# Start-up constant loads split into two groups with their waits moved to first use, and reordered loads in the second pass

A Trainium2 kernel in raw Bass, reviewed for correctness before it was run.

## The reference

~~~python
import numpy as np
import jax
import jax.numpy as jnp
def _softmax(x, axis=-1):
    return jax.nn.softmax(x, axis=axis)
def _gelu(x):
    return jax.nn.gelu(x, approximate=True)
def _silu(x):
    return jax.nn.silu(x)
def _sigmoid(x):
    return jax.nn.sigmoid(x)
def _layernorm(x, axis=-1, eps=1e-05):
    m = jnp.mean(x, axis=axis, keepdims=True)
    v = jnp.var(x, axis=axis, keepdims=True)
    return (x - m) / jnp.sqrt(v + eps)
def _scatter_add(tgt, idx, src, axis=0):
    return tgt.at[idx].add(src)
def _segment_sum(src, seg, n):
    return jax.ops.segment_sum(src, seg, n)
kernel_name = 'mk_decoder_postln_d1_seqx_r2_0c94f0'
def setup_inputs(seed: int=0):
    np.random.seed(seed)
    _w = jnp.asarray
    def _rec_inputs():
        import jax
        import jax.numpy as jnp
        _rk = jax.random.key(seed)
        x = -0.0003929 + 0.9999 * jax.random.normal(jax.random.fold_in(_rk, 1), (8, 1024, 512), jnp.float32)
        _lenS = 1024 - jax.random.randint(jax.random.fold_in(_rk, 7), (8,), 0, max(1, 1024 // 4) + 1, jnp.int32)
        _lenS2 = 64 - jax.random.randint(jax.random.fold_in(_rk, 8), (8,), 0, max(1, 64 // 4) + 1, jnp.int32)
        _ctx_2048P = jax.random.normal(jax.random.fold_in(_rk, 11), (8, 16, 1024), jnp.float32)
        _ctx_2048c = jax.random.dirichlet(jax.random.fold_in(_rk, 511), 0.3 * jnp.ones((16,), jnp.float32), (8, 64))
        _ctx_2048t = jnp.einsum('bsk,bkd->bsd', _ctx_2048c, _ctx_2048P)
        _ctx_2048t = _ctx_2048t * jax.lax.rsqrt(jnp.mean(jnp.square(_ctx_2048t)) + 1e-12) * 0.953939
        ctx_2048 = 4.13588e-05 + 0.999923 * (_ctx_2048t + 0.3 * jax.random.normal(jax.random.fold_in(_rk, 611), (8, 64, 1024), jnp.float32))
        _validS = jnp.arange(1024)[None, :] < _lenS[:, None]
        _validS2 = jnp.arange(64)[None, :] < _lenS2[:, None]
        _causal = jnp.tril(jnp.ones((1024, 1024), dtype=bool))
        mask_BxS2_if0 = jnp.where(jnp.ones((8, 64), dtype=bool), 4, 0).astype(jnp.int32)
        return (x, ctx_2048, mask_BxS2_if0)
    x, ctx_2048, mask_BxS2_if0 = _rec_inputs()
    def _L0_attn_setup():
        import jax, jax.numpy as jnp
        import numpy as np
        import math
        D_MODEL = 512
        N_HEAD = 16
        D_HEAD = D_MODEL // N_HEAD
        D_KMAP = 128
        B, L = (4, 2048)
        def _fourier_kernel(x, proj_mat):
            p = jnp.einsum('blhd,dm->blhm', x, proj_mat) / math.sqrt(D_HEAD)
            return jnp.concatenate([jnp.cos(p), jnp.sin(p)], axis=-1) / math.sqrt(D_KMAP)
        key = jax.random.key(seed)
        ks = jax.random.split(key, 10)
        s = 1.0 / math.sqrt(D_MODEL)
        inp = {'x': jax.random.normal(ks[0], (B, L, D_MODEL), dtype=jnp.float32), 'proj_mat': jax.random.normal(ks[1], (D_HEAD, D_KMAP), dtype=jnp.float32), 'Wq': jax.random.uniform(ks[2], (D_MODEL, D_MODEL), minval=-s, maxval=s), 'bq': jax.random.uniform(ks[3], (D_MODEL,), minval=-s, maxval=s), 'Wk': jax.random.uniform(ks[4], (D_MODEL, D_MODEL), minval=-s, maxval=s), 'bk': jax.random.uniform(ks[5], (D_MODEL,), minval=-s, maxval=s), 'Wv': jax.random.uniform(ks[6], (D_MODEL, D_MODEL), minval=-s, maxval=s), 'bv': jax.random.uniform(ks[7], (D_MODEL,), minval=-s, maxval=s), 'Wo': jax.random.uniform(ks[8], (D_MODEL, D_MODEL), minval=-s, maxval=s), 'bo': jax.random.uniform(ks[9], (D_MODEL,), minval=-s, maxval=s)}
        return inp
    _L0_attn_all = _L0_attn_setup()
    _L0_attn_in = {k: v for k, v in _L0_attn_all.items() if k in ('proj_mat', 'Wq', 'bq', 'Wk', 'bk', 'Wv', 'bv', 'Wo', 'bo')}
    del _L0_attn_all
    def _L0_xattn_setup():
        import jax, jax.numpy as jnp
        import numpy as np
        B, L, P = (4, 2048, 512)
        D_MODEL = 512
        D_GLOBAL = 1024
        HEADDIM = 32
        EPSILON = 0.001
        RMS_EPS = 1e-05
        def rmsnorm(x, g, eps=RMS_EPS):
            var = jnp.mean(jnp.square(x), axis=-1, keepdims=True)
            return x * jax.lax.rsqrt(var + eps) * g
        def _hnet_depool(h, h_patch_full, patch_lens):
            h_patch = h_patch_full[..., :D_MODEL]
            bsz, plen = (h_patch.shape[0], h_patch.shape[1])
            seqlen = h.shape[1]
            logp = jnp.full((bsz, plen), -EPSILON, dtype=jnp.float32)
            bidx = jnp.cumsum(patch_lens, axis=1) - 1
            boundary_mask = jnp.zeros((bsz, seqlen), dtype=jnp.int32)
            boundary_mask = boundary_mask.at[jnp.arange(bsz)[:, None], bidx].set(1)
            dt = (-jnp.log(-jnp.expm1(logp))).astype(h_patch.dtype)
            x = h_patch / dt[..., None]
            n_heads = D_MODEL // HEADDIM
            A = -jnp.ones((n_heads,), dtype=jnp.float32)
            bcoef = jnp.exp(logp).astype(h_patch.dtype)
            x4 = x.reshape(bsz, plen, n_heads, HEADDIM)
            a = jnp.exp(dt[:, :, None] * A[None, None, :])
            u = (dt * bcoef)[:, :, None, None] * x4
            a_b = jnp.broadcast_to(a[..., None], u.shape)
            def comb(lft, rgt):
                aL, uL = lft
                aR, uR = rgt
                return (aL * aR, uL * aR + uR)
            _, s = jax.lax.associative_scan(comb, (a_b, u), axis=1)
            depool = s.reshape(bsz, plen, D_MODEL)
            plug = jnp.clip(jnp.cumsum(boundary_mask, axis=1) - 1, 0, plen - 1)
            depool_out = depool[jnp.arange(bsz)[:, None], plug]
            return depool_out + h
        key = jax.random.key(seed)
        k1, k2, k3, k4 = jax.random.split(key, 4)
        embeds = jax.random.normal(k1, (B, L, D_MODEL), dtype=jnp.float32)
        patch_embeds = jax.random.normal(k2, (B, P, D_GLOBAL), dtype=jnp.float32)
        patch_lens = jnp.full((B, P), L // P, dtype=jnp.int64)
        W_in = jax.random.normal(k3, (D_MODEL, D_MODEL), dtype=jnp.float32) * 0.02
        b_in = jnp.zeros((D_MODEL,), dtype=jnp.float32)
        g_res = jnp.ones((D_MODEL,), dtype=jnp.float32)
        g_init = jnp.ones((D_GLOBAL,), dtype=jnp.float32)
        return {'embeds': embeds, 'patch_embeds': patch_embeds, 'patch_lens': patch_lens, 'W_in': W_in, 'b_in': b_in, 'g_res': g_res, 'g_init': g_init}
    _L0_xattn_all = _L0_xattn_setup()
    _L0_xattn_in = {k: v for k, v in _L0_xattn_all.items() if k in ('W_in', 'b_in', 'g_res', 'g_init')}
    del _L0_xattn_all
    def _L0_ffn_setup():
        import jax, jax.numpy as jnp
        import numpy as np
        BLOCK_SIZE = 32
        FP6_E2M3_MAX = 7.5
        def _build_fp6_e2m3_grid():
            vals = set()
            for bits in range(64):
                s = bits >> 5 & 1
                e = bits >> 3 & 3
                m = bits & 7
                v = m / 8.0 if e == 0 else (1.0 + m / 8.0) * 2.0 ** (e - 1)
                vals.add(-v if s else v)
            return np.array(sorted(vals), dtype=np.float32)
        _GRID = jnp.asarray(_build_fp6_e2m3_grid())
        def _nearest_on_grid(x, grid):
            idx = jnp.clip(jnp.searchsorted(grid, x), 0, grid.shape[0] - 1)
            idx_lo = jnp.maximum(idx - 1, 0)
            v_hi = grid[idx]
            v_lo = grid[idx_lo]
            return jnp.where(jnp.abs(x - v_lo) <= jnp.abs(x - v_hi), v_lo, v_hi)
        def _mx_quantize(t, eps=1e-30):
            rows, K = t.shape
            blocks = t.reshape(rows, K // BLOCK_SIZE, BLOCK_SIZE)
            scales = jnp.maximum(jnp.max(jnp.abs(blocks), axis=-1) / FP6_E2M3_MAX, eps)
            q = _nearest_on_grid(blocks / scales[..., None], _GRID)
            return (q, scales)
        key = jax.random.key(seed)
        k1, k2, k3 = jax.random.split(key, 3)
        x = jax.random.normal(k1, (8, 4096, 512), dtype=jnp.float32)
        weight = jax.random.normal(k2, (512, 512), dtype=jnp.float32) * 0.02
        bias = jax.random.normal(k3, (512,), dtype=jnp.float32) * 0.02
        return {'x': x, 'weight': weight, 'bias': bias}
    _L0_ffn_all = _L0_ffn_setup()
    _L0_ffn_in = {k: v for k, v in _L0_ffn_all.items() if k in ('weight', 'bias')}
    del _L0_ffn_all
    return {'x': x, 'ctx_2048': ctx_2048, 'mask_BxS2_if0': mask_BxS2_if0, 'L0_attn_proj_mat': _L0_attn_in['proj_mat'], 'L0_attn_Wq': _L0_attn_in['Wq'], 'L0_attn_bq': _L0_attn_in['bq'], 'L0_attn_Wk': _L0_attn_in['Wk'], 'L0_attn_bk': _L0_attn_in['bk'], 'L0_attn_Wv': _L0_attn_in['Wv'], 'L0_attn_bv': _L0_attn_in['bv'], 'L0_attn_Wo': _L0_attn_in['Wo'], 'L0_attn_bo': _L0_attn_in['bo'], 'L0_xattn_W_in': _L0_xattn_in['W_in'], 'L0_xattn_b_in': _L0_xattn_in['b_in'], 'L0_xattn_g_res': _L0_xattn_in['g_res'], 'L0_xattn_g_init': _L0_xattn_in['g_init'], 'L0_ffn_weight': _L0_ffn_in['weight'], 'L0_ffn_bias': _L0_ffn_in['bias']}
def reference(x, ctx_2048, mask_BxS2_if0, L0_attn_proj_mat, L0_attn_Wq, L0_attn_bq, L0_attn_Wk, L0_attn_bk, L0_attn_Wv, L0_attn_bv, L0_attn_Wo, L0_attn_bo, L0_xattn_W_in, L0_xattn_b_in, L0_xattn_g_res, L0_xattn_g_init, L0_ffn_weight, L0_ffn_bias):
    import jax
    import jax.numpy as jnp
    def _L0_attn_ref(x, proj_mat, Wq, bq, Wk, bk, Wv, bv, Wo, bo):
        import jax, jax.numpy as jnp
        import numpy as np
        import math
        D_MODEL = 512
        N_HEAD = 16
        D_HEAD = D_MODEL // N_HEAD
        D_KMAP = 128
        B, L = (4, 2048)
        def _fourier_kernel(x, proj_mat):
            p = jnp.einsum('blhd,dm->blhm', x, proj_mat) / math.sqrt(D_HEAD)
            return jnp.concatenate([jnp.cos(p), jnp.sin(p)], axis=-1) / math.sqrt(D_KMAP)
        Bv, Lv, _ = x.shape
        q = (x @ Wq.T + bq).reshape(Bv, Lv, N_HEAD, D_HEAD)
        k = (x @ Wk.T + bk).reshape(Bv, Lv, N_HEAD, D_HEAD)
        v = (x @ Wv.T + bv).reshape(Bv, Lv, N_HEAD, D_HEAD)
        q_prime = _fourier_kernel(q, proj_mat)
        k_prime = _fourier_kernel(k, proj_mat)
        kv = jnp.einsum('blhm,blhd->bhmd', k_prime, v)
        out = jnp.einsum('blhm,bhmd->blhd', q_prime, kv)
        out = out.reshape(Bv, Lv, D_MODEL)
        return out @ Wo.T + bo
    def _L0_xattn_ref(embeds, patch_embeds, patch_lens, W_in, b_in, g_res, g_init):
        import jax, jax.numpy as jnp
        import numpy as np
        B, L, P = (4, 2048, 512)
        D_MODEL = 512
        D_GLOBAL = 1024
        HEADDIM = 32
        EPSILON = 0.001
        RMS_EPS = 1e-05
        def rmsnorm(x, g, eps=RMS_EPS):
            var = jnp.mean(jnp.square(x), axis=-1, keepdims=True)
            return x * jax.lax.rsqrt(var + eps) * g
        def _hnet_depool(h, h_patch_full, patch_lens):
            h_patch = h_patch_full[..., :D_MODEL]
            bsz, plen = (h_patch.shape[0], h_patch.shape[1])
            seqlen = h.shape[1]
            logp = jnp.full((bsz, plen), -EPSILON, dtype=jnp.float32)
            bidx = jnp.cumsum(patch_lens, axis=1) - 1
            boundary_mask = jnp.zeros((bsz, seqlen), dtype=jnp.int32)
            boundary_mask = boundary_mask.at[jnp.arange(bsz)[:, None], bidx].set(1)
            dt = (-jnp.log(-jnp.expm1(logp))).astype(h_patch.dtype)
            x = h_patch / dt[..., None]
            n_heads = D_MODEL // HEADDIM
            A = -jnp.ones((n_heads,), dtype=jnp.float32)
            bcoef = jnp.exp(logp).astype(h_patch.dtype)
            x4 = x.reshape(bsz, plen, n_heads, HEADDIM)
            a = jnp.exp(dt[:, :, None] * A[None, None, :])
            u = (dt * bcoef)[:, :, None, None] * x4
            a_b = jnp.broadcast_to(a[..., None], u.shape)
            def comb(lft, rgt):
                aL, uL = lft
                aR, uR = rgt
                return (aL * aR, uL * aR + uR)
            _, s = jax.lax.associative_scan(comb, (a_b, u), axis=1)
            depool = s.reshape(bsz, plen, D_MODEL)
            plug = jnp.clip(jnp.cumsum(boundary_mask, axis=1) - 1, 0, plen - 1)
            depool_out = depool[jnp.arange(bsz)[:, None], plug]
            return depool_out + h
        h = rmsnorm(embeds, g_res)
        h = jnp.einsum('bld,ed->ble', h, W_in) + b_in
        h_patch = rmsnorm(patch_embeds, g_init)
        return _hnet_depool(h, h_patch, patch_lens)
    def _L0_ffn_ref(x, weight, bias):
        import jax, jax.numpy as jnp
        import numpy as np
        BLOCK_SIZE = 32
        FP6_E2M3_MAX = 7.5
        def _build_fp6_e2m3_grid():
            vals = set()
            for bits in range(64):
                s = bits >> 5 & 1
                e = bits >> 3 & 3
                m = bits & 7
                v = m / 8.0 if e == 0 else (1.0 + m / 8.0) * 2.0 ** (e - 1)
                vals.add(-v if s else v)
            return np.array(sorted(vals), dtype=np.float32)
        _GRID = jnp.asarray(_build_fp6_e2m3_grid())
        def _nearest_on_grid(x, grid):
            idx = jnp.clip(jnp.searchsorted(grid, x), 0, grid.shape[0] - 1)
            idx_lo = jnp.maximum(idx - 1, 0)
            v_hi = grid[idx]
            v_lo = grid[idx_lo]
            return jnp.where(jnp.abs(x - v_lo) <= jnp.abs(x - v_hi), v_lo, v_hi)
        def _mx_quantize(t, eps=1e-30):
            rows, K = t.shape
            blocks = t.reshape(rows, K // BLOCK_SIZE, BLOCK_SIZE)
            scales = jnp.maximum(jnp.max(jnp.abs(blocks), axis=-1) / FP6_E2M3_MAX, eps)
            q = _nearest_on_grid(blocks / scales[..., None], _GRID)
            return (q, scales)
        batch_shape = x.shape[:-1]
        in_features = x.shape[-1]
        x2 = x.astype(jnp.float32).reshape(-1, in_features)
        w2 = weight.astype(jnp.float32)
        xq, xs = _mx_quantize(x2)
        wq, ws = _mx_quantize(w2)
        xd = (xq * xs[..., None]).reshape(x2.shape)
        wd = (wq * ws[..., None]).reshape(w2.shape)
        out = xd @ wd.T + bias
        return out.reshape(*batch_shape, -1)
    x = _layernorm(x + _L0_attn_ref(x, L0_attn_proj_mat, L0_attn_Wq, L0_attn_bq, L0_attn_Wk, L0_attn_bk, L0_attn_Wv, L0_attn_bv, L0_attn_Wo, L0_attn_bo), axis=-1)
    x = _layernorm(x + _L0_xattn_ref(x, ctx_2048, mask_BxS2_if0, L0_xattn_W_in, L0_xattn_b_in, L0_xattn_g_res, L0_xattn_g_init), axis=-1)
    x = _layernorm(x + _L0_ffn_ref(x, L0_ffn_weight, L0_ffn_bias), axis=-1)
    return x
_drawn_inputs = setup_inputs
def setup_inputs(seed=0):
    import zlib
    import numpy as np
    out = dict(_drawn_inputs(seed))
    spreads = {'L0_xattn_b_in': (0.0, 0.1), 'L0_xattn_g_res': (1.0, 0.2), 'L0_xattn_g_init': (1.0, 0.2)}
    factors = {'L0_attn_bq': 8.0, 'L0_attn_bk': 8.0, 'L0_attn_bo': 31.678, 'L0_ffn_bias': 3.102}
    for name, (base, spread) in spreads.items():
        noise = np.random.default_rng([zlib.crc32(name.encode()), seed]).standard_normal(out[name].shape)
        drawn = base * np.exp(spread * noise) if base else spread * noise
        out[name] = jnp.asarray(drawn.astype(out[name].dtype))
    for name, factor in factors.items():
        out[name] = (out[name] * factor).astype(out[name].dtype)
    return out
~~~

## The kernel before

This version passed the check below.

Parts that the change does not touch are left out, as marked.

~~~python
from contextlib import ExitStack
import numpy as np
import concourse.bass as bass
from concourse import mybir
from concourse.alu_op_type import AluOpType as ALU
F32 = mybir.dt.float32
F32R = mybir.dt.float32r
BF16 = mybir.dt.bfloat16
I32 = mybir.dt.int32
ACT = mybir.ActivationFunctionType
AX_X = mybir.AxisListType.X
P = 128
BATCH, SEQ, D = 8, 1024, 512
HEADS, DH, MAP = 16, 32, 128
PATCHES, DCTX = 64, 1024
KD = D // P
CHUNK = 512
TPC = CHUNK // P
CHUNKS = SEQ // CHUNK
HPG = P // DH
GROUPS = HEADS // HPG
UNIT = 1024
HALF = UNIT // HPG
KUNITS = CHUNKS * GROUPS * 2
UNITS = 2 * KUNITS
START = 21
ROW = D + 1
RMS_COL = D
LN_EPS = 1e-5
RMS_EPS = 1e-5
ROUND = 12582912.0
TWO_PI = float(np.nextafter(np.float32(2 * np.pi), np.float32(0)))
HALF_PI = float(np.float32(np.pi / 2))
TURNS = 1.0 / (2 * np.pi * np.sqrt(DH))
BLOCK = 32
FP6_MAX = 7.5
SCALE_MIN = 1e-30
NBLK = D // BLOCK
FP6_ROUND = 1.5 * 2.0 ** 20
EXPONENT = 0x7F800000
MAGNITUDE = 0x7FFFFFFF
class Order:
# ... lines 43 to 47 left out
    def place(self, mode, step, back=0):
# ... lines 49 to 55 left out
        return self.full[step] - self.left
    def of(self, mode, step, by):
        return self.place(mode, step, back=by in self.left_over and step not in self.left_over)
    def at(self, i, mode, step, back=0):
# ... lines 60 to 67 left out
def attention_steps():
    K = lambda c, g: ("k", c, g)
    Q = lambda c, g: ("q", c, g)
    V = lambda c, t: ("v", c, t)
    W = lambda c, t: ("wo", c, t)
# ... lines 73 to 96 left out
def attention(nc, x, xT, WqT, bq, WkT, bk, WvT, bv, WoT, bo, proj, eye, lens, triangle, WinT, g_res, Wf,
              b_in, g_init, decay, places, kept, normed):
    steps, left = attention_steps()
    GEMM = ("k", "q", "v", "wo", "kvt")
# ... lines 101 to 105 left out
    with ctx:
        sb = lambda name, shape, dt=F32: ctx.enter_context(nc.sbuf_tensor(name, shape, dt))
        ps = lambda name, shape: ctx.enter_context(nc.psum_tensor(name, shape, F32))
        sem = lambda name: ctx.enter_context(nc.semaphore(name))
# ... lines 110 to 112 left out
        proj_lo = sb("proj_lo", [P, 2, MAP], F32R)
        bias = {"k": sb("bk_col", [P, GROUPS]), "q": sb("bq_col", [P, GROUPS])}
        bv_all = sb("bv_all", [P, D])
        bo_all = sb("bo_all", [P, D])
        ident, ends = kept.ident, kept.ends
        half_power = sb("half_power", [P, 2, TPC])
        eps = sb("eps", [P, 2, TPC])
# ... lines 120 to 139 left out
        bank = [ps(f"bank{r}", [P, D]) for r in range(2)]
        xt_loaded, x_loaded, stored = sem("xt_loaded"), sem("x_loaded"), kept.stored
        split_hi, x_split = sem("split_hi"), sem("x_split")
        x_biased = sem("x_biased")
        out_done, out_free = sem("out_done"), sem("out_free")
        product_done, bank_free, hi_ready = sem("product_done"), sem("bank_free"), sem("hi_ready")
        phase_ready, rounded, frac_ready, fold_ready = sem("phase_ready"), sem("rounded"), sem("frac_ready"), sem("fold_ready")
        feat_ready, feat_used = sem("feat_ready"), sem("feat_used")
        kv_saved = sem("kv_saved")
        summed, stats_done, moments_done = sem("summed"), sem("stats_done"), sem("moments_done")
        ln_step, ln_ready, normed_ready = sem("ln_step"), sem("ln_ready"), sem("normed_ready")
        in_rows = lambda a: a[:].rearrange("p a b -> p (a b)").rearrange("p (k o) -> p k o", k=KD)
        stage = {"v": in_rows(feat[0]), "k": in_rows(feat[1]), "q": v[1][:], "o": res[:, :, 0:D]}
        pstage = sb("proj_stage", [P, 2, MAP])
        w_in = {m: sem(f"w{m}_in") for m in "vkqo"}
        const_in, zeroed, proj_in, scaled = sem("const_in"), sem("zeroed"), sem("proj_in"), sem("scaled")
        w_hi_done = sem("w_hi_done")
        w_split = {m: sem(f"w{m}_split") for m in "vkqo"}
        proj_hi_done, proj_split = sem("proj_hi_done"), sem("proj_split")
        wf_grid, wround, wq, win_stage = kept.xt_raw, v[0][:], v[1][:], in_rows(feat[2])
        wf_bank = [phases[:, m // 2, (m % 2) * D:(m % 2 + 1) * D] for m in range(KD)]
        g_res_col = sb("g_res_col", [P, KD])
        lens_i, lens_f, wrapped = sb("lens_i", [PATCHES, BATCH], I32), sb("lens_f", [PATCHES, BATCH]), sb("wrapped", [PATCHES, BATCH])
        triangle_sb = sb("triangle_sb", [PATCHES, PATCHES])
        constants_in = sem("constants_in")
        win_in, win_hi_done, win_split = sem("win_in"), sem("win_hi_done"), sem("win_split")
        wf_turned, wf_hi_done, wf_split = sem("wf_turned"), sem("wf_hi_done"), sem("wf_split")
        lens_ready, ends_summed, ends_step = sem("lens_ready"), sem("ends_summed"), sem("ends_step")
        wf_in, wf_step, wf_moved = sem("wf_in"), sem("wf_step"), sem("wf_moved")
        wscale, winv = sb("wscale", [P, KD, NBLK]), sb("winv", [P, KD, NBLK])
        in_blocks = lambda a: a[:].rearrange("p k (b j) -> p k b j", j=BLOCK)
        per_block = lambda a: a[:].unsqueeze(3).to_broadcast([P, KD, NBLK, BLOCK])
        const_loads = [(bv_all[:], bv.rearrange("(a n) -> a n", a=1).to_broadcast([P, D])), (bias["k"][:], bk), (bias["q"][:], bq),
                       (ident[:], eye), (bo_all[:], bo.rearrange("(a n) -> a n", a=1).to_broadcast([P, D])),
                       (g_res_col[:], g_res), (lens_i[:], lens), (triangle_sb[:], triangle), (kept.decay[:], decay)]
        const_loads += [(kept.patch_of_row[h * PATCHES:(h + 1) * PATCHES, :], places[1:PATCHES + 1].rearrange("(p a) -> p a", a=1))
                        for h in range(P // PATCHES)]
        CONSTS = 16 * len(const_loads)
        xT_v = xT.rearrange("(k p) (c t) -> c p k t", p=P, t=CHUNK)
        x_v = x.rearrange("(c l p) d -> c p l d", p=P, l=TPC)
        normed_v = normed.rearrange("(c l p) d -> c p l d", p=P, l=TPC)
        LAST = BATCH
        first_uses = [next(s for s in steps if s[0] in ("k", "v") and s[1] == c) for c in range(CHUNKS)]
        def batch_of(i, step):
            return i - 1 if step in left else i
        def runs(mode, step):
            return (step in left) if mode == "tail" else (mode == "loop" or step not in left)
        block = ctx.enter_context(nc.Block())
        @block.sync
        def _(sp):
            def load_xt(k):
                wait(sp, x_split, k)
                sp.dma_start(kept.xt_raw[:], xT_v[k]).then_inc(xt_loaded, 16)
            def load_x(k):
                wait(sp, stored, 16 * k)
                if isinstance(k, int) and k == 0:
                    sp.wait_ge(w_split["o"], 1)
                sp.dma_start(res[:, :, 0:D], x_v[k]).then_inc(x_loaded, 16)
            def store(k):
                sp.wait_ge(normed_ready, k + 1)
                sp.dma_start(normed_v[k], res[:]).then_inc(stored, 16)
            def batch(i, mode):
                if mode == "tail":
                    sp.wait_ge(out_done, out_order.at(i, mode, ("out", UNITS - 3)) + 1)
                    sp.dma_start(win_stage, WinT.rearrange("(k p) o -> p k o", p=P)).then_inc(win_in, 16)
                    sp.dma_start(kv_rows[0:PATCHES, :, :].rearrange("p g m -> p (g m)"),
                                 places.rearrange("(a n) -> a n", a=1).to_broadcast([PATCHES, SEQ])).then_inc(constants_in, 16)
                    sp.wait_ge(out_done, out_order.at(i, mode, ("out", UNITS - 1)) + 1)
                    sp.dma_start(kv_cols[:, 0, :], b_in.rearrange("(a n) -> a n", a=1).to_broadcast([P, D])).then_inc(constants_in, 16)
                    sp.dma_start(kv_cols[0:PATCHES, 1, :], g_init.rearrange("(a n) -> a n", a=1)[:, 0:D].to_broadcast([PATCHES, D])).then_inc(constants_in, 16)
                    sp.wait_ge(constants_in, 16 * 3)
                    store(2 * i - 1)
                    return
                if mode == "first":
                    load_xt(0)
                    for m, w in (("v", WvT), ("k", WkT)):
                        sp.dma_start(stage[m], w.rearrange("(k p) o -> p k o", p=P)).then_inc(w_in[m], 16)
                    sp.wait_ge(zeroed, 1)
                    for r in range(HPG):
                        sp.dma_start(pstage[DH * r:DH * r + DH, r % 2, :], proj).then_inc(proj_in, 16)
                    for m, w in (("q", WqT), ("o", WoT)):
                        sp.dma_start(stage[m], w.rearrange("(k p) o -> p k o", p=P)).then_inc(w_in[m], 16)
                load_xt(2 * i + 1)
                if mode != "last":
                    load_xt(2 * i + 2)
                else:
                    sp.wait_ge(x_split, 2 * LAST)
                    sp.dma_start(wf_grid[:], Wf.rearrange("(k p) i -> p k i", p=P)).then_inc(wf_in, 16)
                if mode != "first":
                    store(2 * i - 1)
# ... lines 230 to 232 left out
            batch(0, "first")
            with sp.Fori(1, LAST - 1) as i:
                batch(i, "loop")
            batch(LAST - 1, "last")
            batch(LAST, "tail")
        @block.gpsimd
        def _(pool):
            def split(i, c, mode):
                k = 2 * i + c
                pool.wait_ge(xt_loaded, 16 * (k + 1))
                if mode != "first":
                    last_query = ("q", c, GROUPS - 1)
                    pool.wait_ge(product_done, order.at(i, mode, last_query, back=last_query not in left) + 1)
                if mode != "first" or c != 0:
                    for n in range(KD):
                        last = pool.tensor_tensor(xt_hi[c][:, n, :], kept.xt_raw[:, n, :], zero[:].to_broadcast([P, CHUNK]), ALU.add)
                    last.then_inc(split_hi, 1)
                pool.wait_ge(split_hi, k + 1)
                for n in range(KD):
                    last = pool.tensor_tensor(xt_lo[c][:, n, :], kept.xt_raw[:, n, :], xt_hi[c][:, n, :].bitcast(F32), ALU.subtract)
                last.then_inc(x_split, 1)
            def add_bias(k):
                pool.wait_ge(x_loaded, 16 * (k + 1))
                for t in range(TPC):
                    last = pool.tensor_tensor(res[:, t, 0:D], res[:, t, 0:D], bo_all[:], ALU.add)
                last.then_inc(x_biased, 1)
            LN_STEPS = 7
            def powers(k):
                var = moments[:, :, 1]
                shifted, rstd, vr, square, inv, scale = (ln[:, n, :] for n in range(6))
                base = k * LN_STEPS
                def step(n, instruction):
                    instruction.then_inc(ln_step, 1)
                    pool.wait_ge(ln_step, base + n)
                pool.wait_ge(moments_done, k + 1)
                step(1, pool.tensor_tensor(shifted, var, eps[:, 0, :], ALU.add))
                step(2, pool.tensor_tensor(rstd, shifted, half_power[:, 0, :], ALU.pow))
                step(3, pool.tensor_tensor(vr, var, rstd, ALU.mult))
# ... lines 271 to 288 left out
            def batch(i, mode):
# ... lines 290 to 292 left out
                    pool.wait_ge(wf_moved, 5)
                    return
                if mode == "first":
                    split(i, 0, mode)
                split(i, 1, mode)
                if mode != "first":
                    powers(2 * i - 1)
                if mode != "last":
                    split(i + 1, 0, "loop")
                add_bias(2 * i)
                if mode == "last":
                    round_weight()
                powers(2 * i)
                add_bias(2 * i + 1)
            pool.wait_ge(zeroed, 1)
            pool.wait_ge(const_in, CONSTS)
            batch(0, "first")
            with pool.Fori(1, LAST - 1) as i:
                batch(i, "loop")
            batch(LAST - 1, "last")
            batch(LAST, "tail")
        @block.tensor
        def _(pe):
            def product(out, left_hi, left_lo, right_hi, right_lo):
                for n in range(KD):
                    pe.matmul(out, left_hi(n), right_hi(n), start=(n == 0), stop=False)
                    pe.matmul(out, left_hi(n), right_lo(n), start=False, stop=False)
                    last = pe.matmul(out, left_lo(n), right_hi(n), start=False, stop=(n == KD - 1))
                return last
            def batch(i, mode):
                def freed(*places):
                    wait(pe, bank_free, i * order.n + max(places) + 1)
                for s in steps:
# ... lines 326 to 331 left out
                    if mode == "first":
# ... lines 333 to 336 left out
                        if s == ("kvt", 0):
                            pe.wait_ge(const_in, CONSTS)
                            pe.wait_ge(w_split["o"], 1)
                    if s in first_uses:
# ... lines 341 to 353 left out
                    elif kind == "phase":
                        u = s[1]
                        U = UNITS * own + u
# ... lines 357 to 398 left out
                    elif kind == "out":
# ... lines 400 to 403 left out
                        if u < KUNITS + len(out_part):
                            pe.wait_ge(kv_saved, 2 * own + u - KUNITS + 1)
                        wait(pe, out_free, out_order.at(i, mode, s) - len(out_part) + 1)
                        b = out_part[u % len(out_part)]
                        f = feat[u % 3]
# ... lines 409 to 414 left out
                    elif kind == "wo":
                        _, c, t = s
                        freed(n - 2)
                        pe.wait_ge(out_free, i * out_order.n + out_order.of(mode, ("out", KUNITS + 8 * c + 7), s) + 1)
                        rows = slice(t * P, t * P + P)
                        product(b[:], lambda m: att_hi[:, m, rows], lambda m: att_lo[:, m, rows],
# ... lines 421 to 424 left out
            batch(LAST, "tail")
            pe.wait_ge(lens_ready, 1)
            pe.wait_ge(out_free, out_order.at(LAST, "tail", ("out", UNITS - 1)) + 1)
            pe.matmul(kv_sum[0:PATCHES, 0, 0:BATCH], triangle_sb[:], lens_f[:], start=True, stop=True).then_inc(ends_summed, 1)
            pe.wait_ge(wf_moved, 5)
            pe.wait_ge(frac_ready, UNITS * LAST)
# ... lines 431 to 435 left out
        def _(act):
            def features(i, mode, u, by):
                own = batch_of(i, by)
                U = UNITS * own + u
# ... lines 440 to 444 left out
                elif u >= 3:
                    act.wait_ge(out_done, i * out_order.n + out_order.of(mode, ("out", before), by) + 1)
                elif mode != "first":
                    last_body = ("out", before) not in left
                    act.wait_ge(out_done, out_order.at(i, mode, ("out", before), back=last_body) + 1)
                act.activation(f[:, 1, :], frac[u % 2][:], ACT.Sin, scale=-TWO_PI)
                act.wait_ge(fold_ready, U + 1)
                act.activation(f[:, 0, :], fold[:], ACT.Sin, scale=-TWO_PI, bias=HALF_PI).then_inc(feat_ready, 1)
            def batch(i, mode):
                for s in steps:
# ... lines 455 to 459 left out
                    elif kind == "phase":
                        u = s[1]
                        U = UNITS * batch_of(i, s) + u
                        act.wait_ge(phase_ready, U + 1)
                        wait(act, feat_ready, U - 1)
                        wait(act, fold_ready, U - 1)
                        act.activation(frac[u % 2][:], phases[:, u % 2, :], ACT.Identity, bias=ROUND).then_inc(rounded, 1)
                        if u >= 1:
                            features(i, mode, u - 1, s)
                    elif kind in ("k", "q"):
                        _, c, g = s
                        b = bank[order.ring(mode, s, 2)]
                        k = (0 if kind == "k" else CHUNKS * GROUPS) + c * GROUPS + g
                        st = stack[k % 2]
                        act.wait_ge(product_done, order.at(i, mode, s) + 1)
                        wait(act, phase_ready, UNITS * batch_of(i, s) + 2 * k - 2)
                        for lo in (0, 1):
                            part = slice(64 * lo, 64 * lo + 64)
                            last = act.activation(st[part, lo, :], b[part, :], ACT.Identity, bias=bias[kind][part, g:g + 1])
                        last.then_inc(hi_ready, 1)
                    elif kind == "out":
                        u = s[1]
                        b = out_part[u % len(out_part)]
                        c, g, half = (u - KUNITS) // (2 * GROUPS), (u // 2) % GROUPS, u % 2
                        act.wait_ge(out_done, out_order.at(i, mode, s) + 1)
                        act.activation(att_hi[:, g, half * HALF:(half + 1) * HALF], b, ACT.Identity).then_inc(hi_ready, 1)
            for to, of in const_loads:
                act.dma_start(to, of).then_inc(const_in, 16)
            act.wait_ge(xt_loaded, 16)
            for n in range(KD):
                last = act.activation(xt_hi[0][:, n, :], kept.xt_raw[:, n, :], ACT.Identity)
            last.then_inc(split_hi, 1)
            act.wait_ge(const_in, CONSTS)
            batch(0, "first")
            with act.Fori(1, LAST) as i:
                batch(i, "loop")
            batch(LAST, "tail")
            act.wait_ge(win_in, 16)
            for m in range(KD):
                act.activation(whi["k"][:, m, :], win_stage[:, m, :], ACT.Identity, scale=g_res_col[:, m:m + 1]).then_inc(win_hi_done, 1)
            for m in range(KD):
                act.wait_ge(wf_turned, m + 1)
                act.activation(whi["v"][:, m, :], wf_bank[m], ACT.Identity).then_inc(wf_hi_done, 1)
        @block.vector
        def _(dve):
            def split_weight(n, m):
                dve.wait_ge(w_in[m], 16)
                dve.tensor_copy(whi[m][:], stage[m]).then_inc(w_hi_done, 1)
                dve.wait_ge(w_hi_done, n + 1)
                dve.tensor_tensor(wlo[m][:], stage[m], whi[m][:].bitcast(F32), ALU.subtract).then_inc(w_split[m], 1)
            def quantise_weight(slot):
                if slot == 21:
                    dve.wait_ge(wf_in, 16)
                    dve.tensor_reduce(wscale[:], in_blocks(wf_grid), AX_X, ALU.max, apply_absolute_value=True).then_inc(wf_step, 1)
                    dve.wait_ge(wf_step, 1)
                    dve.tensor_scalar(wscale[:], wscale[:], 1.0 / FP6_MAX, SCALE_MIN, ALU.mult, ALU.max).then_inc(wf_step, 1)
                    dve.wait_ge(wf_step, 2)
                    dve.reciprocal(winv[:], wscale[:]).then_inc(wf_step, 1)
                elif slot == 22:
                    dve.wait_ge(wf_step, 3)
                    dve.tensor_tensor(in_blocks(wf_grid), in_blocks(wf_grid), per_block(winv), ALU.mult).then_inc(wf_step, 1)
                elif slot == 23:
                    dve.wait_ge(wf_step, 4)
                    dve.tensor_scalar(wround.bitcast(I32), wf_grid[:].bitcast(I32), EXPONENT, None, ALU.bitwise_and).then_inc(wf_step, 1)
                    dve.wait_ge(wf_step, 5)
                    dve.tensor_scalar(wround, wround, 1.0, FP6_ROUND, ALU.max, ALU.mult).then_inc(wf_step, 1)
                elif slot == 29:
                    dve.wait_ge(wf_moved, 3)
# ... lines 528 to 546 left out
            def batch(i, mode):
                for s in steps:
                    if not runs(mode, s):
                        continue
                    if mode == "tail" and s[0] == "phase":
                        quantise_weight(s[1])
                    if mode == "tail" and s == ("norm", 1):
                        split_linear()
                        split_quantised()
# ... lines 556 to 568 left out
                    elif kind == "fold":
                        u = s[1]
                        U = UNITS * own + u
# ... lines 572 to 585 left out
                    elif kind == "v":
                        _, c, t = s
                        dve.wait_ge(product_done, n + 1)
                        if mode != "first":
                            dve.wait_ge(feat_used, KUNITS * (i - 1) + 8 * c + 8)
                        dve.tensor_tensor(v[c][:, t, :], b[:], bv_all[:], ALU.add).then_inc(bank_free, 1)
                    elif kind == "kvsave":
                        pair = slice(2 * s[1], 2 * s[1] + 2)
# ... lines 594 to 631 left out
                        last.then_inc(normed_ready, 1)
            dve.memset(half_power[:, 0, :], -0.5)
            dve.memset(half_power[:, 1, :], 0.5)
            dve.memset(eps[:, 0, :], LN_EPS)
            dve.memset(eps[:, 1, :], RMS_EPS)
            dve.memset(zero[:], 0.0)
            dve.memset(pstage[:], 0.0).then_inc(zeroed, 1)
            split_weight(0, "v")
            split_weight(1, "k")
            dve.wait_ge(proj_in, 16 * HPG)
            dve.tensor_scalar(pstage[:], pstage[:], TURNS, None, ALU.mult).then_inc(scaled, 1)
            dve.wait_ge(scaled, 1)
            dve.tensor_copy(proj_hi[:], pstage[:]).then_inc(proj_hi_done, 1)
            dve.wait_ge(proj_hi_done, 1)
            dve.tensor_tensor(proj_lo[:], pstage[:], proj_hi[:].bitcast(F32), ALU.subtract).then_inc(proj_split, 1)
            dve.wait_ge(const_in, CONSTS)
            dve.tensor_copy(lens_f[:], lens_i[:]).then_inc(lens_ready, 1)
            batch(0, "first")
            with dve.Fori(1, LAST) as i:
                batch(i, "loop")
            batch(LAST, "tail")
PAIR = 2
TILES = range(PAIR)
PAIRS = BATCH * SEQ // (PAIR * P)
PPB = SEQ // (PAIR * P)
BODY_BATCHES = 2
BODY = BODY_BATCHES * PPB
BODIES = PAIRS // BODY
LIN, SCALE, QUANT, BACK, FFN = 1, 2, 3, 3, 4
RING = BODY
def slot_steps(s):
    new_batch = s % PPB == 0
# ... lines 664 to 675 left out
def context_and_quantised(nc, normed, ctx_in, bf, kept, out):
    slots = [slot_steps(s) for s in range(BODY)]
    GEMM = ("lin", "turn", "ffn", "back")
    every = [x for slot in slots for x in slot]
# ... lines 680 to 683 left out
    with ctx:
        sb = lambda name, shape, dt=F32: ctx.enter_context(nc.sbuf_tensor(name, shape, dt))
        ps = lambda name, shape: ctx.enter_context(nc.psum_tensor(name, shape, F32))
        sem = lambda name: ctx.enter_context(nc.semaphore(name))
        win_hi, win_lo, wf_hi, wf_lo, ident, ends = kept.win_hi, kept.win_lo, kept.wf_hi, kept.wf_lo, kept.ident, kept.ends
        b_in_all, g_init_all, decay, patch_of_row = kept.kv_cols[:, 0, :], kept.kv_cols[0:PATCHES, 1, :], kept.decay, kept.patch_of_row
        bf_all = sb("bf_all", [P, D])
# ... lines 691 to 727 left out
        table_parts = [sb(f"table_parts{b}", [P, D], F32R) for b in range(BODY_BATCHES)]
        x_loaded = [sem(f"x2_loaded{r}") for r in range(RING)]
        stored = [sem(f"stored2_{r}") for r in range(RING)]
        context_in = sem("context_in")
        product_done, bank_free, hi_ready = sem("product2_done"), sem("bank2_free"), sem("hi2_ready")
# ... lines 733 to 738 left out
        rstd_ready, shift_ready, normed2, normed3 = sem("rstd_ready"), sem("shift_ready"), sem("normed2"), sem("normed3")
        normed_v = normed.rearrange("(n l p) d -> n p l d", p=P, l=PAIR)
        out_v = out.rearrange("b (n l p) d -> (b n) p l d", p=P, l=PAIR)
        def runs(mode, step):
            return step[1] < 0 if mode == "tail" else (mode == "loop" or step[1] >= 0)
        def place(mode, step):
            if step in order.full:
                return order.place(mode, step)
            return order.place(mode, (step[0], step[1] + BODY, *step[2:]), back=1)
        def slots_of(mode):
            return enumerate(slots[:FFN] if mode == "tail" else slots)
        def norms_of(mode, s):
            return [(lag, first) for what, lag, first in (("lin", LIN, 0), ("ffn", FFN, PAIR)) if runs(mode, (what, s - lag))]
        STATS = {
            "first": lambda i, s: PAIR * (max(0, s + 1 - LIN) + max(0, s + 1 - FFN)),
            "loop": lambda i, s: i * (2 * PAIR * BODY) + PAIR * ((s + 1 - LIN) + (s + 1 - FFN)),
            "tail": lambda i, s: i * (2 * PAIR * BODY) + PAIR * (s + 1 - FFN),
        }
        block = ctx.enter_context(nc.Block())
        @block.sync
        def _(sp):
            def body(i, mode):
                for s, _ in slots_of(mode):
                    if s % PPB == 0:
                        b = BODY_BATCHES * i + s // PPB
                        wait(sp, patch_ready, b)
                        sp.dma_start(context[:], ctx_in[b]).then_inc(context_in, 16)
                    if mode != "first":
                        sp.wait_ge(stored[s % RING], 16 * i)
                    sp.dma_start(xs[s % RING][:], normed_v[BODY * i + s]).then_inc(x_loaded[s % RING], 16)
            body(0, "first")
            sp.wait_ge(kept.stored, 16 * CHUNKS * BATCH)
            with sp.Fori(1, BODIES) as i:
                body(i, "loop")
        @block.gpsimd
        def _(pool):
            wide = lambda a: a[:].unsqueeze(2).to_broadcast([P, PAIR * NBLK, BLOCK])
            blocks = lambda a: a[:].rearrange("p (b j) -> p b j", j=BLOCK)
            def body(i, mode):
                for s, steps in slots_of(mode):
                    for step in steps:
                        kind, k = step[0], step[1]
                        pair = BODY * i + k
                        if kind == "select" and mode != "tail":
                            pool.wait_ge(mean_square_ready, BODY_BATCHES * i + k // PPB + 1)
                            pool.tensor_tensor(shifted_square[:], mean_square[:], rms_eps[:], ALU.add).then_inc(square_shifted, 1)
                            pool.wait_ge(square_shifted, BODY_BATCHES * i + k // PPB + 1)
                            pool.tensor_tensor(ctx_inv[:], shifted_square[:], minus_half[0:PATCHES, 0:1], ALU.pow).then_inc(ctx_inv_ready, 1)
                        elif kind == "scale" and runs(mode, step):
                            pool.wait_ge(scale_ready, pair + 1)
                            if mode != "first" or k >= 2:
                                pool.wait_ge(product_done, i * order.n + place(mode, ("back", k - 2, PAIR - 1)) + 1)
                            for t in TILES:
                                rows = scaled[k % 2][:, t * D:(t + 1) * D].rearrange("p (b j) -> p b j", j=BLOCK)
                                of = xs[k % RING][:, t, 0:D].rearrange("p (b j) -> p b j", j=BLOCK)
                                by = inv[:, t * NBLK:(t + 1) * NBLK].unsqueeze(2).to_broadcast([P, NBLK, BLOCK])
                                last = pool.tensor_tensor(rows, of, by, ALU.mult)
                            last.then_inc(y_ready, 1)
                        elif kind == "norms":
                            slot = BODY * i + s
                            pool.wait_ge(means_ready, 2 * (slot + 1))
                            wait(pool, var_ready, STATS[mode](i, s))
# ... lines 801 to 804 left out
                            pool.tensor_tensor(shift[:], neg_mean[:], rstd[:], ALU.mult).then_inc(shift_ready, 1)
                        elif kind == "quant" and runs(mode, step):
                            pool.wait_ge(rounded, pair + 1)
                            pool.tensor_tensor(quantised[:], quantised[:], grid[:], ALU.subtract).then_inc(q_ready, 1)
                            pool.wait_ge(q_ready, pair + 1)
                            pool.tensor_tensor(blocks(scaled[k % 2]), blocks(quantised), wide(scale[k % 2]), ALU.mult).then_inc(d_ready, 1)
                            for t in TILES:
                                last = pool.tensor_tensor(xs[k % RING][:, t, 0:D], xs[k % RING][:, t, 0:D], bf_all[:], ALU.add)
                            last.then_inc(biased, 1)
            pool.wait_ge(bias_in, 16)
            pool.wait_ge(const_set, 1)
            body(0, "first")
# ... lines 817 to 820 left out
        def _(pe):
# ... lines 822 to 828 left out
            def body(i, mode):
                def freed(*places):
                    wait(pe, bank_free, i * order.n + max(places) + 1)
                for step in (x for _, steps in slots_of(mode) for x in steps if runs(mode, x)):
# ... lines 833 to 839 left out
                    if kind == "turn":
                        pe.wait_ge(x_loaded[k % RING], 16 * (i + 1))
                        freed(last_use)
                        for m in range(KD):
# ... lines 844 to 863 left out
                    elif kind == "back":
                        pe.wait_ge(d_ready, BODY * i + k + 1)
                        freed(last_use)
                        for m in range(KD):
# ... lines 868 to 878 left out
        def _(act):
            def store(i, k):
                pair = BODY * i + k
                act.wait_ge(normed3, PAIR * (pair + 1))
                act.dma_start(out_v[pair], xs[k % RING][:, :, 0:D]).then_inc(stored[k % RING], 16)
            def body(i, mode):
                for s, steps in slots_of(mode):
                    if mode != "first" or s > FFN:
                        store(i, s - FFN - 1)
                    for step in steps:
                        kind, k = step[0], step[1]
                        if kind in ("turn", "back") and runs(mode, step):
                            t = step[2]
                            act.wait_ge(product_done, order.at(i, mode, step) + 1)
                            to = (turn_hi if kind == "turn" else back_hi)[t]
                            act.activation(to[:], bank[order.ring(mode, step, len(bank))][:], ACT.Identity).then_inc(hi_ready, 1)
                        elif kind == "select" and mode != "tail":
                            act.wait_ge(context_in, 16 * (BODY_BATCHES * i + k // PPB + 1))
# ... lines 897 to 901 left out
                        elif kind == "norms":
                            act.wait_ge(means_ready, 2 * (BODY * i + s + 1))
                            for lag, first in norms_of(mode, s):
                                for n in range(first, first + PAIR):
                                    act.activation(centred[n][:], xs[(s - lag) % RING][:, n - first, 0:D], ACT.Square, scale=D ** -0.5,
                                                   bias=neg_part[:, n:n + 1], accum_out=var[:, n:n + 1]).then_inc(var_ready, 1)
                    act.wait_ge(shift_ready, BODY * i + s + 1)
                    for kind, lag, ready, first in (("lin", LIN, normed2, 0), ("ffn", FFN, normed3, PAIR)):
                        if not runs(mode, (kind, s - lag)):
                            continue
                        for t in TILES:
                            n = first + t
                            rows = xs[(s - lag) % RING][:, t, 0:D]
                            act.activation(rows, rows, ACT.Identity, scale=rstd[:, n:n + 1], bias=shift[:, n:n + 1]).then_inc(ready, 1)
            act.dma_start(bf_all[:], bf.rearrange("(a n) -> a n", a=1).to_broadcast([P, D])).then_inc(bias_in, 16)
            body(0, "first")
            with act.Fori(1, BODIES) as i:
# ... lines 919 to 921 left out
            for r in range(RING):
                act.wait_ge(stored[r], 16 * BODIES)
        @block.vector
        def _(dve):
            def body(i, mode):
                for s, steps in slots_of(mode):
                    slot = BODY * i + s
                    for step in steps:
# ... lines 930 to 952 left out
                        elif kind == "count":
                            dve.wait_ge(counted, batch + 1)
                            dve.tensor_scalar(is_end[:], counts[:], 1.0, None, ALU.min).then_inc(counts_read, 1)
                            dve.wait_ge(counts_read, batch + 1)
                            dve.tensor_tensor_scan(ended[:], is_end[:], most[:].to_broadcast([P, SEQ]), 0.0, ALU.add, ALU.min).then_inc(ended_ready, 1)
                        elif kind == "choose":
                            dve.wait_ge(ended_ready, batch + 1)
# ... lines 960 to 966 left out
                        elif kind == "scale":
# ... lines 968 to 973 left out
                            dve.wait_ge(peak_ready, pair + 1)
                            dve.tensor_scalar(of[:], of[:], 1.0 / FP6_MAX, SCALE_MIN, ALU.mult, ALU.max).then_inc(scale_known, 1)
                            dve.wait_ge(scale_known, pair + 1)
                            dve.reciprocal(inv[:], of[:]).then_inc(scale_ready, 1)
                        elif kind == "ffn":
                            dve.wait_ge(product_done, n + 1)
# ... lines 980 to 1026 left out
class Kept:
    def __init__(self, nc, ctx):
        sb = lambda name, shape, dt=F32: ctx.enter_context(nc.sbuf_tensor(name, shape, dt))
# ... lines 1030 to 1035 left out
        self.stored = ctx.enter_context(nc.semaphore("stored"))
# ... lines 1037 to 1039 left out
def program(nc, t, out):
    normed = nc.dram_tensor("normed", (BATCH * SEQ, ROW), F32, kind="Internal").ap()
# ... lines 1042 to 1047 left out
def kernel(**inputs):
# ... lines 1049 to 1052 left out
    tensors = {n: nc.dram_tensor(n, a.shape, mybir.dt.from_np(a.dtype), kind="ExternalInput").ap() for n, a in arrays.items()}
    out = nc.dram_tensor("out", (BATCH, SEQ, D), F32, kind="ExternalOutput").ap()
# ... lines 1055 to 1057 left out
~~~

## The change

The first batch should start sooner. Only the three biases that the first projections need (`bv_all`, `bk`, `bq`) are waited for at the start, on a new semaphore `bias_in`. The other eight constant loads are issued after the first activation split and waited for where they are first needed: the transpose, the residual bias, and the length conversion, which moves to the tail. In the second pass the sync engine issues each pair's row load before the context load of a new batch, so the first transposes need not queue behind the context.

~~~diff
--- before.py
+++ after.py
@@ -151,9 +151,9 @@
         in_rows = lambda a: a[:].rearrange("p a b -> p (a b)").rearrange("p (k o) -> p k o", k=KD)
         stage = {"v": in_rows(feat[0]), "k": in_rows(feat[1]), "q": v[1][:], "o": res[:, :, 0:D]}
         pstage = sb("proj_stage", [P, 2, MAP])
         w_in = {m: sem(f"w{m}_in") for m in "vkqo"}
-        const_in, zeroed, proj_in, scaled = sem("const_in"), sem("zeroed"), sem("proj_in"), sem("scaled")
+        bias_in, const_in, zeroed, proj_in, scaled = sem("bias_in"), sem("const_in"), sem("zeroed"), sem("proj_in"), sem("scaled")
         w_hi_done = sem("w_hi_done")
         w_split = {m: sem(f"w{m}_split") for m in "vkqo"}
         proj_hi_done, proj_split = sem("proj_hi_done"), sem("proj_split")
         wf_grid, wround, wq, win_stage = kept.xt_raw, v[0][:], v[1][:], in_rows(feat[2])
@@ -168,14 +168,14 @@
         wf_in, wf_step, wf_moved = sem("wf_in"), sem("wf_step"), sem("wf_moved")
         wscale, winv = sb("wscale", [P, KD, NBLK]), sb("winv", [P, KD, NBLK])
         in_blocks = lambda a: a[:].rearrange("p k (b j) -> p k b j", j=BLOCK)
         per_block = lambda a: a[:].unsqueeze(3).to_broadcast([P, KD, NBLK, BLOCK])
-        const_loads = [(bv_all[:], bv.rearrange("(a n) -> a n", a=1).to_broadcast([P, D])), (bias["k"][:], bk), (bias["q"][:], bq),
-                       (ident[:], eye), (bo_all[:], bo.rearrange("(a n) -> a n", a=1).to_broadcast([P, D])),
+        bias_loads = [(bv_all[:], bv.rearrange("(a n) -> a n", a=1).to_broadcast([P, D])), (bias["k"][:], bk), (bias["q"][:], bq)]
+        const_loads = [(ident[:], eye), (bo_all[:], bo.rearrange("(a n) -> a n", a=1).to_broadcast([P, D])),
                        (g_res_col[:], g_res), (lens_i[:], lens), (triangle_sb[:], triangle), (kept.decay[:], decay)]
         const_loads += [(kept.patch_of_row[h * PATCHES:(h + 1) * PATCHES, :], places[1:PATCHES + 1].rearrange("(p a) -> p a", a=1))
                         for h in range(P // PATCHES)]
-        CONSTS = 16 * len(const_loads)
+        BIASES, CONSTS = 16 * len(bias_loads), 16 * len(const_loads)
         xT_v = xT.rearrange("(k p) (c t) -> c p k t", p=P, t=CHUNK)
         x_v = x.rearrange("(c l p) d -> c p l d", p=P, l=TPC)
         normed_v = normed.rearrange("(c l p) d -> c p l d", p=P, l=TPC)
         LAST = BATCH
@@ -251,8 +251,10 @@
                 for n in range(KD):
                     last = pool.tensor_tensor(xt_lo[c][:, n, :], kept.xt_raw[:, n, :], xt_hi[c][:, n, :].bitcast(F32), ALU.subtract)
                 last.then_inc(x_split, 1)
             def add_bias(k):
+                if isinstance(k, int) and k == 0:
+                    pool.wait_ge(const_in, CONSTS)
                 pool.wait_ge(x_loaded, 16 * (k + 1))
                 for t in range(TPC):
                     last = pool.tensor_tensor(res[:, t, 0:D], res[:, t, 0:D], bo_all[:], ALU.add)
                 last.then_inc(x_biased, 1)
@@ -304,9 +306,8 @@
                     round_weight()
                 powers(2 * i)
                 add_bias(2 * i + 1)
             pool.wait_ge(zeroed, 1)
-            pool.wait_ge(const_in, CONSTS)
             batch(0, "first")
             with pool.Fori(1, LAST - 1) as i:
                 batch(i, "loop")
             batch(LAST - 1, "last")
@@ -482,15 +483,17 @@
                         b = out_part[u % len(out_part)]
                         c, g, half = (u - KUNITS) // (2 * GROUPS), (u // 2) % GROUPS, u % 2
                         act.wait_ge(out_done, out_order.at(i, mode, s) + 1)
                         act.activation(att_hi[:, g, half * HALF:(half + 1) * HALF], b, ACT.Identity).then_inc(hi_ready, 1)
-            for to, of in const_loads:
-                act.dma_start(to, of).then_inc(const_in, 16)
+            for to, of in bias_loads:
+                act.dma_start(to, of).then_inc(bias_in, 16)
             act.wait_ge(xt_loaded, 16)
             for n in range(KD):
                 last = act.activation(xt_hi[0][:, n, :], kept.xt_raw[:, n, :], ACT.Identity)
             last.then_inc(split_hi, 1)
-            act.wait_ge(const_in, CONSTS)
+            for to, of in const_loads:
+                act.dma_start(to, of).then_inc(const_in, 16)
+            act.wait_ge(bias_in, BIASES)
             batch(0, "first")
             with act.Fori(1, LAST) as i:
                 batch(i, "loop")
             batch(LAST, "tail")
@@ -508,8 +511,10 @@
                 dve.wait_ge(w_hi_done, n + 1)
                 dve.tensor_tensor(wlo[m][:], stage[m], whi[m][:].bitcast(F32), ALU.subtract).then_inc(w_split[m], 1)
             def quantise_weight(slot):
                 if slot == 21:
+                    dve.wait_ge(const_in, CONSTS)
+                    dve.tensor_copy(lens_f[:], lens_i[:]).then_inc(lens_ready, 1)
                     dve.wait_ge(wf_in, 16)
                     dve.tensor_reduce(wscale[:], in_blocks(wf_grid), AX_X, ALU.max, apply_absolute_value=True).then_inc(wf_step, 1)
                     dve.wait_ge(wf_step, 1)
                     dve.tensor_scalar(wscale[:], wscale[:], 1.0 / FP6_MAX, SCALE_MIN, ALU.mult, ALU.max).then_inc(wf_step, 1)
@@ -643,10 +648,9 @@
             dve.wait_ge(scaled, 1)
             dve.tensor_copy(proj_hi[:], pstage[:]).then_inc(proj_hi_done, 1)
             dve.wait_ge(proj_hi_done, 1)
             dve.tensor_tensor(proj_lo[:], pstage[:], proj_hi[:].bitcast(F32), ALU.subtract).then_inc(proj_split, 1)
-            dve.wait_ge(const_in, CONSTS)
-            dve.tensor_copy(lens_f[:], lens_i[:]).then_inc(lens_ready, 1)
+            dve.wait_ge(bias_in, BIASES)
             batch(0, "first")
             with dve.Fori(1, LAST) as i:
                 batch(i, "loop")
             batch(LAST, "tail")
@@ -758,15 +762,15 @@
         @block.sync
         def _(sp):
             def body(i, mode):
                 for s, _ in slots_of(mode):
+                    if mode != "first":
+                        sp.wait_ge(stored[s % RING], 16 * i)
+                    sp.dma_start(xs[s % RING][:], normed_v[BODY * i + s]).then_inc(x_loaded[s % RING], 16)
                     if s % PPB == 0:
                         b = BODY_BATCHES * i + s // PPB
                         wait(sp, patch_ready, b)
                         sp.dma_start(context[:], ctx_in[b]).then_inc(context_in, 16)
-                    if mode != "first":
-                        sp.wait_ge(stored[s % RING], 16 * i)
-                    sp.dma_start(xs[s % RING][:], normed_v[BODY * i + s]).then_inc(x_loaded[s % RING], 16)
             body(0, "first")
             sp.wait_ge(kept.stored, 16 * CHUNKS * BATCH)
             with sp.Fori(1, BODIES) as i:
                 body(i, "loop")
~~~

## The check

The check is the build for the chip, then a run in the instruction-level simulator with its race detector on. The run must end, and the outputs must be finite and agree with the reference within bounds. The ways it can end:

A. it passes
B. a data race: two accesses to the same memory (SBUF, PSUM or DRAM) that nothing orders, a PSUM bank conflict among them
C. a semaphore race: a wait that different increments can meet, or an increment or clear that is not ordered with a wait and can change what the wait sees
D. deadlock or hang: instructions wait on each other for ever, whether the build finds the cycle, the simulator stops, or the run times out
E. NaN or inf turns up in an output or on the way
F. wrong values: finite, but they differ from the reference by more than the check allows
G. a read of memory that was never written or still holds another tile's data, or an access out of bounds
H. the build refuses the kernel: no space, an operand or instruction that the hardware rules do not allow, or a check of the builder such as low-precision accumulation
I. the chip stops the program with an error

## The review, before the run

**Counts.** `bias_loads` has three entries, so `BIASES` is 48. `const_loads` has six plus `P // PATCHES` = 2, so `CONSTS` falls from 176 to 128. `CONSTS` is computed after the `+=`. Every wait asks for the full total, so no partial set of DMA completions can satisfy one.

**The three biases.** ScalarE reads `bias["k"]` and `bias["q"]` and VectorE reads `bv_all`. Both engines now run `wait_ge(bias_in, BIASES)` before `batch(0, "first")`.

**`bo_all`.** The visible reader is `add_bias` on GpSimd.
- The guard `isinstance(k, int) and k == 0` fires in `batch(0, "first")`, where `2 * i` is the Python int 0.
- It does not fire in the loop, where `k` is symbolic, or at 14 in the "last" batch. Later calls follow in program order.
- Earlier GpSimd work in the first batch is `split`, which uses `xt_raw`, `zero`, `xt_hi` and `xt_lo`. These are covered by `zeroed`, `xt_loaded` and `split_hi`, and the rewrite of `xt_hi[0]` and `xt_lo[0]` in `split(i + 1, 0, "loop")` by its `product_done` wait.

**`ident` and `triangle_sb`.** TensorE keeps its own `pe.wait_ge(const_in, CONSTS)` at `("kvt", 0)` of the first batch. The triangle matmul comes after the tail.

**`g_res_col`.** ScalarE reads it in the tail and no longer waits on `const_in` itself.
- The order is transitive. TensorE waits on `const_in`, then raises `out_done`. The sync engine waits on `out_done`, then issues the `win_in` load. ScalarE waits on `win_in`.
- ScalarE also waits on `out_done` directly, many times. A happens-before detector accepts this chain.

**`lens_f`.** The copy moves to `quantise_weight(21)`, behind its own `const_in` wait.
- Slot 21 does run in the tail: slot 22 needs `wf_step` at 3, which only slot 21 raises.
- The visible reader is the TensorE matmul after the tail, behind `lens_ready` at 1. There is one increment, and nothing visible needs it earlier.

**Deadlock at start.** ScalarE issues the constant DMAs after `act.wait_ge(xt_loaded, 16)`. The sync engine's first `load_xt(0)` meets that wait without any dependence on constants. No engine that waits on `const_in` is upstream of that load.

**`decay` and `patch_of_row`.** These are read in the second pass. TensorE, GpSimd and VectorE have each waited for all the constant loads by then.

**Second pass, buffers.** `xs[s]` is still loaded behind `stored[s % RING]` at `16 * i`. `context` is still loaded behind `patch_ready` at `b`. Neither buffer loses its guard, and each semaphore receives the same increments.

**Second pass, cycle hunt.**
- The context of batch 2i+1 now follows the `xs[4]` load, which needs the previous body's pair 4 stored.
- ScalarE issues that store at the start of slot 1 of body i, since `s - FFN - 1` = -4. It needs only work finished by the end of slot 0, which includes the context load of batch 2i but not that of batch 2i+1.
- By the `k // PPB` index, the select for that context should come at slot 4.
- For batch 2i, `stored[0]` comes from slot 5 of the previous body, which does not need that context.

**Second pass, first body.** `xs[0]` now precedes the first context load, but no wait separated the two before. `xs[4]` no longer follows `patch_ready` at 1.
- This would matter only if `xs[4]` overlaid `res`, which the last store may still be reading.
- `xs[0]` to `xs[3]` had no such wait, and `patch_ready` does not visibly follow `kept.stored`.
- The rows read lie in the first 2048, whose stores the sync engine has already waited for in `load_x`.

**Numerics.** Operations and operands are unchanged, and no new read precedes its write.

**Least trust.** The name `sem("bias_in")` deserves the least. The second pass has its own Python variable `bias_in`, and its string is in a part left out. If both strings match and the builder requires unique semaphore names, the build would refuse. The first scope has closed by then, and semaphores are handles, so this is unlikely. The `xs[4]` overlay comes second.

Chances: A 0.86, B 0.04, C 0.01, D 0.02, E 0.005, F 0.01, G 0.01, H 0.04, I 0.005.

Forecast: A

## The result

The version passed the check.

## Which parts matter

Each of these was run through the same check:

- the change without its part at lines 486 to 492 (from `for to, of in const_loads:`) of the kernel before: deadlocked ("DeadlockException: Deadlock detected! / simulate(): machine quiescent with 46 timeline(s) still parked — deadlock: /   core 0 I-169: parked on SemWait { wait: SyncWait { sync_type: semaphore, id: 108, ant_name: Some("product_done"), wait_mode: sem_ge_imm, wait_value: Some(21), wait_reg: None }, receive_overhead_ns: 35 }")
- the change without its part at lines 762 to 768 (from `if s % PPB == 0:`) of the kernel before: passed the check

## Why

The change splits one semaphore into two and moves waits. It holds because every reader of a constant still has an ordered path from the loads, and every new wait has increments that reach it.

**The early group.** `bias_loads` has three entries, so `BIASES` is 48. ScalarE raises `bias_in` through `act.dma_start(to, of).then_inc(bias_in, 16)` before it waits for anything. ScalarE and VectorE both wait for 48 before `batch(0, "first")`. The loads share one semaphore, which is safe because each wait asks for the full total. The Trainium skill's page "DMA: Bandwidth & Descriptors" says that an intermediate value does not tell which bytes have landed.

**The run without the ScalarE part.** With that part left out, nothing shown in the first pass raises its `bias_in`, because `bias_loads` is issued only there.
- VectorE's `dve.wait_ge(bias_in, BIASES)` stands in code order before its `batch(0, "first")`, where it would raise `bank_free`. VectorE is the holder.
- Work that needs drained banks, or products made after them, comes later and waits for it.
- The tool reports a wait for `product_done` at 21 and 46 parked timelines. The message as printed does not name `bias_in`, so the root is read from the code.

That run removed the bias loop, the later position of `const_loads` and the changed wait together. It does not show that the later position matters.

**The late group.** `const_loads` now has eight entries, so `CONSTS` is 128, computed after the `+=`.
- `bo_all`: GpSimd's wait moved into `add_bias`, under `isinstance(k, int) and k == 0`. The first batch calls `add_bias(0)` with a Python integer, and later calls follow on the same engine. Without the guard, `x_loaded` would not order this read, since the `w_split["o"]` behind it no longer implies that VectorE waited for the constants. GpSimd does wait for `product_done` in `split(i + 1, 0, "loop")` before that call; whether that wait alone would order the read depends on a step order in a part left out (not run).
- `ident`: TensorE keeps `pe.wait_ge(const_in, CONSTS)` at `("kvt", 0)`.
- `g_res_col`: ScalarE has no `const_in` wait of its own left. The order runs from TensorE's wait through `out_done` to the sync engine, then through the `win_in` load to `act.wait_ge(win_in, 16)`.
- `lens_f`: the copy sits in slot 21 behind its own wait. It raises `lens_ready` once, and TensorE waits for that after its tail. Leaving the copy out of both places would leave that wait unmet (not run).

**Start-up order.** `const_loads` is issued after `act.wait_ge(xt_loaded, 16)`. The first `load_xt(0)` needs nothing from the constants, so no cycle closes.

**Second pass.** The row load keeps `stored[s % RING]` and the context load keeps `patch_ready`. The run with the old order also passed, so neither order is needed to pass this check. The store that frees `xs[4]` is issued at slot 1 of its body and needs nothing from the delayed context.

**Not settled.** The moves of the `bo_all` wait and of the `lens_f` copy were not run apart. Some readers of constants are in parts left out, and the pass covers them only as a whole. No timing is shown, so any gain is open.

## On a chip

The simulator pass says nothing about whether the first batch starts sooner or the second pass gains from the new load order; nothing shown measures either. The code waits for the full totals of 48 and 128, which agrees with the DMA page of the Trainium skill, but no run on a chip is shown.

## The review in hindsight

The forecast was right. The deciding step was to list each constant with its reader and find the ordering path after the common wait was removed. The best instance is `g_res_col`, where ScalarE loses its own wait and the order was rebuilt through `out_done` and `win_in`. The cycle hunt in the second pass also agrees with the evidence, since both load orders pass.

One gap is real. The review says that ScalarE and VectorE wait on `bias_in` and counts 48, but never quotes the line that raises it or places that line before the waits. Its section "Deadlock at start" follows only the eight later constants. The run without the ScalarE part deadlocked, and this pairing is the one the code points to. It was sound, but the check was left implicit.

The least trust went to a possible clash of semaphore names. The build accepted the kernel, so that worry did not materialise; whether the two strings match is not shown.

## What to carry to other kernels

When one load group is split over two semaphores, pair every new wait with the line that raises its semaphore, and check that this line is issued before anything that depends on the wait. Here, leaving out the part with the increments while keeping a consumer's wait ended in a deadlock, and the message as printed named a different semaphore. For each engine that loses its wait, list the buffers it still reads and find a direct or transitive order for each. When several DMAs in flight together share a semaphore, wait for their full total, since an intermediate value does not say which data has landed.
